# Placement of the first tile's field-spreading steps within the ScalarE loop that saves the field products

A Trainium2 kernel in raw Bass, reviewed for correctness before it was run.

## The reference

~~~python
import numpy as np
import jax
import jax.numpy as jnp
def _softmax(x, axis=-1):
    return jax.nn.softmax(x, axis=axis)
def _gelu(x):
    return jax.nn.gelu(x, approximate=True)
def _silu(x):
    return jax.nn.silu(x)
def _sigmoid(x):
    return jax.nn.sigmoid(x)
def _layernorm(x, axis=-1, eps=1e-05):
    m = jnp.mean(x, axis=axis, keepdims=True)
    v = jnp.var(x, axis=axis, keepdims=True)
    return (x - m) / jnp.sqrt(v + eps)
def _scatter_add(tgt, idx, src, axis=0):
    return tgt.at[idx].add(src)
def _segment_sum(src, seg, n):
    return jax.ops.segment_sum(src, seg, n)
kernel_name = 'mk_dlrm_tower_d1_rec_r8_7ae8a9'
def setup_inputs(seed: int=0):
    np.random.seed(seed)
    _w = jnp.asarray
    def _rec_inputs():
        import jax
        import jax.numpy as jnp
        _tk = jax.random.key(seed)
        dense_ctx = jax.random.normal(jax.random.fold_in(_tk, 190), (512, 16), jnp.float32)
        ids = jnp.stack([jax.random.randint(jax.random.fold_in(_tk, 200 + f), (512,), 0, v, jnp.int32) for f, v in enumerate([1250, 1000, 1000, 12500, 12500, 125000, 12500, 125000, 1250, 1000, 1000, 1000, 125000, 125000, 12500, 1250, 1000, 125000, 1000, 1000, 1000, 125000, 12500, 125000, 12500, 12500])], axis=1)
        tbl_0 = 0.05 * jax.random.normal(jax.random.fold_in(_tk, 500 + 0), (1250, 32), jnp.float32)
        tbl_1 = 0.05 * jax.random.normal(jax.random.fold_in(_tk, 500 + 1), (1000, 32), jnp.float32)
        tbl_2 = 0.05 * jax.random.normal(jax.random.fold_in(_tk, 500 + 2), (1000, 32), jnp.float32)
        tbl_3 = 0.05 * jax.random.normal(jax.random.fold_in(_tk, 500 + 3), (12500, 32), jnp.float32)
        tbl_4 = 0.05 * jax.random.normal(jax.random.fold_in(_tk, 500 + 4), (12500, 32), jnp.float32)
        tbl_5 = 0.05 * jax.random.normal(jax.random.fold_in(_tk, 500 + 5), (125000, 32), jnp.float32)
        tbl_6 = 0.05 * jax.random.normal(jax.random.fold_in(_tk, 500 + 6), (12500, 32), jnp.float32)
        tbl_7 = 0.05 * jax.random.normal(jax.random.fold_in(_tk, 500 + 7), (125000, 32), jnp.float32)
        tbl_8 = 0.05 * jax.random.normal(jax.random.fold_in(_tk, 500 + 8), (1250, 32), jnp.float32)
        tbl_9 = 0.05 * jax.random.normal(jax.random.fold_in(_tk, 500 + 9), (1000, 32), jnp.float32)
        tbl_10 = 0.05 * jax.random.normal(jax.random.fold_in(_tk, 500 + 10), (1000, 32), jnp.float32)
        tbl_11 = 0.05 * jax.random.normal(jax.random.fold_in(_tk, 500 + 11), (1000, 32), jnp.float32)
        tbl_12 = 0.05 * jax.random.normal(jax.random.fold_in(_tk, 500 + 12), (125000, 32), jnp.float32)
        tbl_13 = 0.05 * jax.random.normal(jax.random.fold_in(_tk, 500 + 13), (125000, 32), jnp.float32)
        tbl_14 = 0.05 * jax.random.normal(jax.random.fold_in(_tk, 500 + 14), (12500, 32), jnp.float32)
        tbl_15 = 0.05 * jax.random.normal(jax.random.fold_in(_tk, 500 + 15), (1250, 32), jnp.float32)
        tbl_16 = 0.05 * jax.random.normal(jax.random.fold_in(_tk, 500 + 16), (1000, 32), jnp.float32)
        tbl_17 = 0.05 * jax.random.normal(jax.random.fold_in(_tk, 500 + 17), (125000, 32), jnp.float32)
        tbl_18 = 0.05 * jax.random.normal(jax.random.fold_in(_tk, 500 + 18), (1000, 32), jnp.float32)
        tbl_19 = 0.05 * jax.random.normal(jax.random.fold_in(_tk, 500 + 19), (1000, 32), jnp.float32)
        tbl_20 = 0.05 * jax.random.normal(jax.random.fold_in(_tk, 500 + 20), (1000, 32), jnp.float32)
        tbl_21 = 0.05 * jax.random.normal(jax.random.fold_in(_tk, 500 + 21), (125000, 32), jnp.float32)
        tbl_22 = 0.05 * jax.random.normal(jax.random.fold_in(_tk, 500 + 22), (12500, 32), jnp.float32)
        tbl_23 = 0.05 * jax.random.normal(jax.random.fold_in(_tk, 500 + 23), (125000, 32), jnp.float32)
        tbl_24 = 0.05 * jax.random.normal(jax.random.fold_in(_tk, 500 + 24), (12500, 32), jnp.float32)
        tbl_25 = 0.05 * jax.random.normal(jax.random.fold_in(_tk, 500 + 25), (12500, 32), jnp.float32)
        _rk = jax.random.fold_in(_tk, 7)
        W_top1 = 0.0606339 * jax.random.normal(jax.random.fold_in(_tk, 801), (272, 512), jnp.float32)
        W_top2 = 0.0441942 * jax.random.normal(jax.random.fold_in(_tk, 802), (512, 256), jnp.float32)
        W_top3 = 0.0625 * jax.random.normal(jax.random.fold_in(_tk, 803), (256, 1), jnp.float32)
        b_top1 = jnp.zeros((512,), jnp.float32)
        b_top2 = jnp.zeros((256,), jnp.float32)
        return (dense_ctx, ids, tbl_0, tbl_1, tbl_2, tbl_3, tbl_4, tbl_5, tbl_6, tbl_7, tbl_8, tbl_9, tbl_10, tbl_11, tbl_12, tbl_13, tbl_14, tbl_15, tbl_16, tbl_17, tbl_18, tbl_19, tbl_20, tbl_21, tbl_22, tbl_23, tbl_24, tbl_25, W_top1, b_top1, W_top2, b_top2, W_top3)
    dense_ctx, ids, tbl_0, tbl_1, tbl_2, tbl_3, tbl_4, tbl_5, tbl_6, tbl_7, tbl_8, tbl_9, tbl_10, tbl_11, tbl_12, tbl_13, tbl_14, tbl_15, tbl_16, tbl_17, tbl_18, tbl_19, tbl_20, tbl_21, tbl_22, tbl_23, tbl_24, tbl_25, W_top1, b_top1, W_top2, b_top2, W_top3 = _rec_inputs()
    def _L0_rec_setup():
        import jax, jax.numpy as jnp
        import numpy as np
        M_FIELDS = 26
        H1 = 128
        H2 = 128
        BATCH = 256
        EMB_K = 32
        def _cin_layer(x_prev, x0, W, b):
            return jnp.einsum('bik,bjk,hij->bhk', x_prev, x0, W) + b[None, :, None]
        key = jax.random.key(seed)
        k0, k1, k2, k3, k4 = jax.random.split(key, 5)
        inputs = jax.random.normal(k0, (BATCH, M_FIELDS, EMB_K), dtype=jnp.float32)
        W1 = jax.random.normal(k1, (H1, M_FIELDS, M_FIELDS), dtype=jnp.float32) * 0.05
        b1 = jax.random.normal(k2, (H1,), dtype=jnp.float32) * 0.05
        W2 = jax.random.normal(k3, (H2, H1, M_FIELDS), dtype=jnp.float32) * 0.05
        b2 = jax.random.normal(k4, (H2,), dtype=jnp.float32) * 0.05
        return {'inputs': inputs, 'W1': W1, 'b1': b1, 'W2': W2, 'b2': b2}
    _L0_rec_all = _L0_rec_setup()
    _L0_rec_in = {k: v for k, v in _L0_rec_all.items() if k in ('W1', 'b1', 'W2', 'b2')}
    del _L0_rec_all
    return {'dense_ctx': dense_ctx, 'ids': ids, 'tbl_0': tbl_0, 'tbl_1': tbl_1, 'tbl_2': tbl_2, 'tbl_3': tbl_3, 'tbl_4': tbl_4, 'tbl_5': tbl_5, 'tbl_6': tbl_6, 'tbl_7': tbl_7, 'tbl_8': tbl_8, 'tbl_9': tbl_9, 'tbl_10': tbl_10, 'tbl_11': tbl_11, 'tbl_12': tbl_12, 'tbl_13': tbl_13, 'tbl_14': tbl_14, 'tbl_15': tbl_15, 'tbl_16': tbl_16, 'tbl_17': tbl_17, 'tbl_18': tbl_18, 'tbl_19': tbl_19, 'tbl_20': tbl_20, 'tbl_21': tbl_21, 'tbl_22': tbl_22, 'tbl_23': tbl_23, 'tbl_24': tbl_24, 'tbl_25': tbl_25, 'W_top1': W_top1, 'b_top1': b_top1, 'W_top2': W_top2, 'b_top2': b_top2, 'W_top3': W_top3, 'L0_rec_W1': _L0_rec_in['W1'], 'L0_rec_b1': _L0_rec_in['b1'], 'L0_rec_W2': _L0_rec_in['W2'], 'L0_rec_b2': _L0_rec_in['b2']}
def reference(dense_ctx, ids, tbl_0, tbl_1, tbl_2, tbl_3, tbl_4, tbl_5, tbl_6, tbl_7, tbl_8, tbl_9, tbl_10, tbl_11, tbl_12, tbl_13, tbl_14, tbl_15, tbl_16, tbl_17, tbl_18, tbl_19, tbl_20, tbl_21, tbl_22, tbl_23, tbl_24, tbl_25, W_top1, b_top1, W_top2, b_top2, W_top3, L0_rec_W1, L0_rec_b1, L0_rec_W2, L0_rec_b2):
    import jax
    import jax.numpy as jnp
    def _L0_rec_ref(inputs, W1, b1, W2, b2):
        import jax, jax.numpy as jnp
        import numpy as np
        M_FIELDS = 26
        H1 = 128
        H2 = 128
        BATCH = 256
        EMB_K = 32
        def _cin_layer(x_prev, x0, W, b):
            return jnp.einsum('bik,bjk,hij->bhk', x_prev, x0, W) + b[None, :, None]
        x1 = _cin_layer(inputs, inputs, W1, b1)
        x2 = _cin_layer(x1, inputs, W2, b2)
        res = jnp.concatenate([x1, x2], axis=1)
        return jnp.sum(res, axis=-1)
    e = jnp.stack([tbl_0[ids[:, 0]], tbl_1[ids[:, 1]], tbl_2[ids[:, 2]], tbl_3[ids[:, 3]], tbl_4[ids[:, 4]], tbl_5[ids[:, 5]], tbl_6[ids[:, 6]], tbl_7[ids[:, 7]], tbl_8[ids[:, 8]], tbl_9[ids[:, 9]], tbl_10[ids[:, 10]], tbl_11[ids[:, 11]], tbl_12[ids[:, 12]], tbl_13[ids[:, 13]], tbl_14[ids[:, 14]], tbl_15[ids[:, 15]], tbl_16[ids[:, 16]], tbl_17[ids[:, 17]], tbl_18[ids[:, 18]], tbl_19[ids[:, 19]], tbl_20[ids[:, 20]], tbl_21[ids[:, 21]], tbl_22[ids[:, 22]], tbl_23[ids[:, 23]], tbl_24[ids[:, 24]], tbl_25[ids[:, 25]]], axis=1)
    z = _L0_rec_ref(e, L0_rec_W1, L0_rec_b1, L0_rec_W2, L0_rec_b2)
    z = z.reshape(z.shape[0], -1)
    h = jnp.concatenate([z, dense_ctx], axis=1)
    h = jnp.maximum(h @ W_top1 + b_top1, 0.0)
    h = jnp.maximum(h @ W_top2 + b_top2, 0.0)
    y = h @ W_top3
    return y
_drawn_inputs = setup_inputs
def setup_inputs(seed=0):
    import zlib
    import numpy as np
    out = dict(_drawn_inputs(seed))
    spreads = {'b_top1': (0.0, 2.0), 'b_top2': (0.0, 0.8)}
    factors = {'tbl_0': 8.0,
     'tbl_1': 8.0,
     'tbl_2': 8.0,
     'tbl_3': 8.0,
     'tbl_4': 8.0,
     'tbl_5': 8.0,
     'tbl_6': 8.0,
     'tbl_7': 8.0,
     'tbl_8': 8.0,
     'tbl_9': 8.0,
     'tbl_10': 8.0,
     'tbl_11': 8.0,
     'tbl_12': 8.0,
     'tbl_13': 8.0,
     'tbl_14': 8.0,
     'tbl_15': 8.0,
     'tbl_16': 8.0,
     'tbl_17': 8.0,
     'tbl_18': 8.0,
     'tbl_19': 8.0,
     'tbl_20': 8.0,
     'tbl_21': 7.701,
     'tbl_22': 8.0,
     'tbl_23': 8.0,
     'tbl_24': 8.0,
     'tbl_25': 8.0,
     'L0_rec_W1': 8.0,
     'L0_rec_W2': 4.119,
     'dense_ctx': 5.77}
    for name, (base, spread) in spreads.items():
        noise = np.random.default_rng([zlib.crc32(name.encode()), seed]).standard_normal(out[name].shape)
        drawn = base * np.exp(spread * noise) if base else spread * noise
        out[name] = jnp.asarray(drawn.astype(out[name].dtype))
    for name, factor in factors.items():
        out[name] = (out[name] * factor).astype(out[name].dtype)
    return out
~~~

## The kernel before

This version deadlocked:

~~~text
DeadlockException: Deadlock detected!
simulate(): machine quiescent with 23 timeline(s) still parked — deadlock:
  core 0 I-1459: parked on DeviceAcquire { device: Engine { engine: PE, component: WAIT_STAGE }, role: OTHER, parts: DeviceParts { mask: 65535, mode: 0 } }
  core 0 I-1459: parked on SemWait { wait: SyncWait { sync_type: semaphore, id: 158, ant_name: Some("f_saved"), wait_mode: sem_ge_imm, wait_value: Some(10), wait_reg: None }, receive_overhead_ns: 29 }
  core 0 I-1461: parked on DeviceAcquire { device: Engine { engine: PE, component: WAIT_STAGE }, role: OTHER, parts: DeviceParts { mask: 65535, mode: 0 } }
  core 0 I-1463: parked on DeviceAcquire { device: Engine { engine: PE, component: WAIT_STAGE }, role: OTHER, parts: DeviceParts { mask: 65535, mode: 0 } }
  core 0 I-1465: parked on DeviceAcquire { device: Engine { engine: PE, component: WAIT_STAGE }, role: OTHER, parts: DeviceParts { mask: 65535, mode: 0 } }
  core 0 I-2197: parked on SemWait { wait: SyncWait { sync_type: semaphore, id: 96, ant_name: Some("barrier_Pool_Activation_PE_DVE_SP_gather"), wait_mode: sem_ge_imm, wait_value: Some(4), wait_reg: None }, receive_overhead_ns: 8 }
  core 0 I-462: parked on SemWait { wait: SyncWait { sync_type: semaphore, id: 168, ant_name: Some("et_ready"), wait_mode: sem_ge_imm, wait_value: Some(1), wait_reg: None }, receive_overhead_ns: 4 }
[cut]
~~~

Parts that the change does not touch are left out, as marked.

~~~python
import concourse.bass as bass
from concourse import mybir
from contextlib import ExitStack
P = 128
BATCH, FIELDS, EMB, HID = 512, 26, 32, 128
DENSE, TOP1, TOP2 = 16, 512, 256
TILES = BATCH // P
QUADS = P // EMB
STEPS = P // QUADS
def tri(m):
    return m * (m + 1) // 2
A, CUT = 14, 9
NB = FIELDS - A
AA0, BB0 = 1, 1 + tri(CUT)
ROWS0 = BB0 + tri(NB)
MID = tri(A) - tri(CUT)
ROWS1 = MID + A
PAIRS = ROWS0 + ROWS1
HALF = 64
SINGLES0, SINGLES1 = FIELDS + 1, FIELDS - CUT + 1
COLS = FIELDS + 2
SHORT = 5
LONG = SINGLES0 - SHORT
NEW = 6
SLOTS = SINGLES0 + NEW
UPPER = SHORT + NEW
Z1_ONE, Z1_MIX = 0, SLOTS
WSLOTS = SLOTS + 2
MIX = [(A, A + 8), (A + 8, FIELDS)]
MIX_ROWS = [8 * A, (NB - 8) * A + MID]
TOP = FIELDS - SHORT
BELOW = TOP - A
NM = A - CUT
MM, LM = ROWS0, ROWS0 + tri(NM)
XU = ROWS0 + MID
SQ = XU + NB * A
TRI = SQ + SHORT * BELOW
FW0, FW = SQ, TRI + tri(BELOW)
HIGH = BB0 + tri(SHORT)
KEPT = BB0
FIRST, STRIDE, LOOK, RUN = 1, 9, 2, 2
LOOKUPS = [FIRST + STRIDE * i + r for i in range(LOOK) for r in range(RUN)]
NL = len(LOOKUPS)
VOCAB, WAYS = 1000, 4
VP = VOCAB // (2 * WAYS)
GROUPS = [(0, 9), (9, 14), (21, 26), (16, 21), (14, 16)]
NG = len(GROUPS)
TURN = 4
TURNS = STEPS // TURN
# ... lines 50 to 62 left out
def program(nc, ids, tables, dense, W1, b1, W2, b2, Wt1, bt1, Wt2, bt2, Wt3, y):
    f32, i32, bf16 = mybir.dt.float32, mybir.dt.int32, mybir.dt.bfloat16
    ALU, ACT = mybir.AluOpType, mybir.ActivationFunctionType
    ctx = ExitStack()
    with ctx:
        def sb(name, shape, dt=f32):
            return ctx.enter_context(nc.sbuf_tensor(name, shape, dt))
        def ps(name):
            return ctx.enter_context(nc.psum_tensor(name, [P, 512], f32))
        def sem(name):
            return ctx.enter_context(nc.semaphore(name))
# ... lines 74 to 77 left out
        DIAG = STEPS * COLS * QUADS
        FK = FW - KEPT
        region1 = sb("region1", [P, max(FIELDS * FK, STEPS * PAIRS + DIAG)])
        F = region1[:, 0:FIELDS * FK].rearrange("p (j n) -> p j n", n=FK)
# ... lines 82 to 88 left out
        WT = region2[:, :].rearrange("p (s h) -> p s h", h=P)
# ... lines 90 to 95 left out
        T = region3[:, :].rearrange("p (i s n) -> p i s n", i=2, n=P)
# ... lines 97 to 110 left out
        L = sb("L", [P, NB + 1, P])
        gmix = sb("gmix", [P, 2, P])
        w1 = sb("w1", [P, FIELDS, FIELDS])
        S = sb("S", [P, FW])
# ... lines 115 to 131 left out
        p_over, p_rows = [p_t[0][0], p_w, p_x, p_w], [p_t[0][1], p_z2, p_h1, p_z2]
        ids_in, w1_in, w2_in, b1_in, small_in, dense_in, top_in = map(
            sem, ("ids_in", "w1_in", "w2_in", "b1_in", "small_in", "dense_in", "top_in"))
        field_in = [[sem(f"field_in{t}_{g}") for g in range(NG)] for t in range(TILES)]
        ident_zero, ident_ready = sem("ident_zero"), sem("ident_ready")
        diag_zero = [sem("diag_zero0"), sem("diag_zero1")]
        static_ready = [sem("static_ready0"), sem("static_ready1")]
        table_in, wsym_zero = sem("table_in"), sem("wsym_zero")
        count_made, count_ready, split, way_ready, over_ready, which_ready, ident_b_ready = map(
            sem, ("count_made", "count_ready", "split", "way_ready", "over_ready", "which_ready", "ident_b_ready"))
        over_done, hot_ready, look_done, chosen_ready, rows_ready = map(
            sem, ("over_done", "hot_ready", "look_done", "chosen_ready", "rows_ready"))
        constants, diag0_zero = sem("constants"), sem("diag0_zero")
        dense_t, dense_saved = sem("dense_t"), sem("dense_saved")
        w2t_done, w2t_saved = sem("w2t_done"), sem("w2t_saved")
        s_sum, s_diag, s_ready, s_ready_dve = sem("s_sum"), sem("s_diag"), sem("s_ready"), sem("s_ready_dve")
        f_done, f_saved = sem("f_done"), sem("f_saved")
        high_two, mid_first, high_first, low_first, wsym_z1, wsym_ready = map(
            sem, ("high_two", "mid_first", "high_first", "low_first", "wsym_z1", "wsym_ready"))
        wt_done = sem("wt_done")
        wt_saved = [sem("wt_saved_act"), sem("wt_saved_dve")]
        et_ready, pairs_ready, diag_ready = map(sem, ("et_ready", "pairs_ready", "diag_ready"))
        t_done = [sem("t0_done"), sem("t1_done")]
        t_saved = [sem("t0_saved"), sem("t1_saved")]
        mix_in = [sem(f"mix_in{t}") for t in range(TILES)]
        z1_done, z2_done, z_saved = map(sem, ("z1_done", "z2_done", "z_saved"))
        h1_done, h1_saved, h2_done, h2_saved, y_done, y_saved = map(
            sem, ("h1_done", "h1_saved", "h2_done", "h2_saved", "y_done", "y_saved"))
        h1_saved_dve, h2_saved_dve = sem("h1_saved_dve"), sem("h2_saved_dve")
        bias_ready, out_done = sem("bias_ready"), sem("out_done")
        W2T = [(max(c - 4, 0), c) for c in range(FIELDS, 0, -4)]
        WT_BANKS = -(-WSLOTS // 4)
        SMALL = 4
        MOVES = 3
        LAST = TILES - 1
        def f_count(j):
            return FIELDS - j
        def h1_sum(c):
            bank = (p_h1, p_w)[c // 2]
            return bank[:, c % 2 * P:(c % 2 + 1) * P]
        def h2_sum(c):
            return p_x[:, P:2 * P] if c == 0 else p_z2[:, P:2 * P]
        def gathered(g):
            return [f for f in range(*GROUPS[g]) if f not in LOOKUPS]
        def columns(k):
            return slice(k * TURN * QUADS, (k + 1) * TURN * QUADS)
        block = ctx.enter_context(nc.Block())
        @block.sync
        def _(sp):
            sp.dma_start(idx[:, :, :], ids.rearrange("(p t) f -> p t f", t=TILES)).then_inc(ids_in, 16)
            sp.dma_start(region2[:, 0:HID * FIELDS], W2.rearrange("h i j -> h (i j)")).then_inc(w2_in, 16)
            sp.wait_ge(w2_in, 16)
            sp.wait_ge(table_in, 16 * NL)
            sp.dma_start(bias[:, 0:1], b1.unsqueeze(1), allow_slow_non_contiguous=True).then_inc(small_in, 16)
            sp.dma_start(bias[:, 1:2], b2.unsqueeze(1), allow_slow_non_contiguous=True).then_inc(small_in, 16)
            sp.dma_start(bias[:, 2:6], bt1.rearrange("(c p) -> p c", p=P),
                         allow_slow_non_contiguous=True).then_inc(small_in, 16)
            sp.dma_start(bias[:, 6:8], bt2.rearrange("(c p) -> p c", p=P),
                         allow_slow_non_contiguous=True).then_inc(small_in, 16)
            sp.dma_start(wt1[:, :, :], Wt1[0:2 * P, :].rearrange("(c p) n -> p c n", p=P)).then_inc(top_in, 16)
            sp.dma_start(wt1d[:, :], Wt1[2 * P:2 * P + DENSE, :]).then_inc(top_in, 16)
            sp.dma_start(wt2[:, :, :], Wt2.rearrange("(c p) n -> p c n", p=P)).then_inc(top_in, 16)
            sp.dma_start(wt3[:, :], Wt3.rearrange("(c p) o -> p (c o)", p=P),
                         allow_slow_non_contiguous=True).then_inc(top_in, 16)
            for t in range(TILES):
                sp.wait_ge(t_saved[1], TURNS * (t + 1))
                if t:
                    sp.wait_ge(z1_done, t)
                for part, (c0, c1) in enumerate(MIX):
                    sp.dma_start(gmix[0:(c1 - c0) * A, part, :],
                                 L[MID:ROWS1, c0 - A:c1 - A, :]).then_inc(mix_in[t], 16)
                sp.dma_start(gmix[MIX_ROWS[1] - MID:MIX_ROWS[1], 1, :], L[0:MID, NB, :]).then_inc(mix_in[t], 16)
            sp.wait_ge(y_saved, TILES)
            sp.dma_start(y.rearrange("b o -> o b"), yrow[:, :, :, :].rearrange("o q s t -> o (q s t)")
                         ).then_inc(out_done, 16)
            sp.wait_ge(out_done, 16)
        @block.gpsimd
        def _(pool):
            nc.gpsimd.memset(ident[:, :], 0.0).then_inc(ident_zero, 1)
            pool.wait_ge(ident_zero, 1)
            nc.gpsimd.affine_select(out=ident[:, :], in_=ident[:, :], compare_op=ALU.not_equal, fill=1.0,
                                    base=0, pattern=[[-1, P]], channel_multiplier=1).then_inc(ident_ready, 1)
            nc.gpsimd.iota(count_i[:, 0:2], [[1, 2]], base=0, channel_multiplier=2).then_inc(count_made, 1)
            nc.gpsimd.iota(count_i[:, 2:2 + WAYS], [[1, WAYS]], base=0, channel_multiplier=0).then_inc(count_made, 1)
            pool.wait_ge(ids_in, 16)
            for t in range(TILES):
                for g in range(NG):
                    for f in gathered(g):
                        pool.indirect_dma_start(
                            rows[:, t, f * EMB:(f + 1) * EMB], None, tables[f],
                            bass.IndirectOffsetOnAxis(ap=idx[:, t, f:f + 1], axis=0),
                        ).then_inc(field_in[t][g], 16)
        @block.scalar
        def _(act):
            act.dma_start(w1[:, :, :], W1).then_inc(w1_in, 16)
            act.dma_start(S[:, 0:1], b1.unsqueeze(1), allow_slow_non_contiguous=True).then_inc(b1_in, 16)
            for i, f in enumerate(LOOKUPS):
                act.dma_start(table[0:VP, i, :, :], tables[f].rearrange("(p g c) k -> p g (c k)", g=2, c=WAYS)
                              ).then_inc(table_in, 16)
            act.dma_start(dense_rows[:, :, :], dense.rearrange("(p t) d -> p t d", t=TILES)).then_inc(dense_in, 16)
            act.wait_ge(constants, 2)
            nc.scalar.copy(e_diag[0][:, :, :, :].rearrange("p s q j -> p (s q j)"),
                           zero_one[:, 0:1].to_broadcast([P, DIAG])).then_inc(diag0_zero, 1)
            nc.scalar.copy(pairs[0][:, :, 0], zero_one[:, 1:2].to_broadcast([P, STEPS]))
            act.wait_ge(diag0_zero, 1)
            for q in range(QUADS):
                part = slice(q * EMB, (q + 1) * EMB)
                last = nc.scalar.copy(e_diag[0][part, :, q, 0:COLS:COLS - 1],
                                      zero_one[part, 1:2].unsqueeze(2).to_broadcast([EMB, STEPS, 2]))
            last.then_inc(static_ready[0], 1)
            def spread(t, g):
                f0, f1 = GROUPS[g]
                act.wait_ge(et_ready, NG * t + g + 1)
                if g == 0:
                    if t < 2:
                        act.wait_ge(static_ready[t], 1)
                    else:
                        act.wait_ge(t_done[1], TURNS * (t - 1))
                if f0 < A:
                    nc.scalar.copy(pairs[t % 2][:, :, ROWS0 + MID + f0:ROWS0 + MID + f1], eT[:, :, f0:f1])
                for q in range(QUADS):
                    part = slice(q * EMB, (q + 1) * EMB)
                    last = nc.scalar.copy(e_diag[t % 2][part, :, q, slot(f0):slot(f1)], eT[part, :, f0:f1])
                last.then_inc(diag_ready, 1)
            def save_first(t, k):
                n, bank = TURNS * t + k, p_t[0][k % 2]
                cols = columns(k)
                act.wait_ge(t_done[0], n + 1)
                sums = bank[:, 0:TURN * SINGLES0 * QUADS].rearrange("p (b q s) -> p s b q", b=TURN, q=QUADS)
                nc.scalar.copy(T[0:ROWS0, t % 2, 0:LONG, cols].rearrange("p s (b q) -> p s b q", q=QUADS),
                               sums[0:ROWS0, 0:LONG, :, :])
                nc.scalar.copy(T[0:HALF, t % 2, LONG:SINGLES0, cols].rearrange("p s (b q) -> p s b q", q=QUADS),
                               sums[0:HALF, LONG:SINGLES0, :, :]).then_inc(t_saved[0], 1)
            def save_z(t):
                act.wait_ge(bias_ready, 1)
                if t:
                    act.wait_ge(h1_done, 2 * t)
                act.wait_ge(z2_done, t + 1)
                nc.scalar.activation(z[:, 1, :], p_z2[:, 0:P], ACT.Identity, bias=bias_k[:, 1:2]).then_inc(z_saved, 1)
                act.wait_ge(z1_done, t + 1)
                nc.scalar.activation(z[:, 0, :], p_x[:, 0:P], ACT.Identity, bias=bias_k[:, 0:1]).then_inc(z_saved, 1)
            def save_h1(t):
                if t:
                    act.wait_ge(h2_done, t)
                act.wait_ge(h1_done, 2 * t + 1)
                for c in range(TOP1 // P // (2 if t == LAST else 1)):
                    if c == 2:
                        act.wait_ge(h1_done, 2 * t + 2)
                    nc.scalar.activation(h1[:, c, :], h1_sum(c), ACT.Relu, bias=bias[:, 2 + c:3 + c]
                                         ).then_inc(h1_saved, 1)
            def save_h2(t):
                act.wait_ge(h2_done, t + 1)
                if t:
                    act.wait_ge(y_done, t)
                for c in range(TOP2 // P // (2 if t == LAST else 1)):
                    last = nc.scalar.activation(h2[:, c, :], h2_sum(c), ACT.Relu, bias=bias[:, 6 + c:7 + c])
                last.then_inc(h2_saved, 1)
            def save_y(t):
                act.wait_ge(y_done, t + 1)
                nc.scalar.copy(yrow[0:1, :, :, t], p_x[0:1, 0:P].rearrange("o (s q) -> o q s", q=QUADS)).then_inc(y_saved, 1)
            act.wait_ge(s_diag, 1)
            for b in range(CUT):
                nc.scalar.copy(S[:, AA0 + tri(b):AA0 + tri(b) + b + 1], pair_sum[:, b, 0:b + 1])
            for m in range(CUT, A):
                nc.scalar.copy(S[:, MM + mm_row(m):MM + mm_row(m) + A - m], pair_sum[:, m, m:A])
            nc.scalar.copy(S[:, LM:XU].rearrange("p (m l) -> p m l", l=CUT), pair_sum[:, CUT:A, 0:CUT])
            nc.scalar.copy(S[:, XU:SQ].rearrange("p (u a) -> p u a", a=A), pair_sum[:, A:FIELDS, 0:A]).then_inc(s_ready, 1)
            for i, (j0, j1) in enumerate(W2T):
                n = j1 - j0
                act.wait_ge(w2t_done, i + 1)
                nc.scalar.copy(w2T[:, j0:j1, :],
                               p_w2[i % 4][:, 0:n * P].rearrange("p (j h) -> p j h", h=P)).then_inc(w2t_saved, 1)
            act.wait_ge(dense_t, 1)
            nc.scalar.copy(denseT[0:DENSE, :, :, :],
                           p_x[0:DENSE, :].rearrange("d (t q s) -> d t s q", t=TILES, q=QUADS)).then_inc(dense_saved, 1)
            def z1_weights():
                act.wait_ge(s_ready, 1)
                act.wait_ge(s_ready_dve, 1)
                nc.scalar.copy(wsym[:, Z1_ONE, 1:ROWS0], S[:, 1:ROWS0])
                for part, (c0, c1) in enumerate(MIX):
                    nc.scalar.copy(
                        wsym[:, Z1_MIX + part, 0:(c1 - c0) * A].rearrange("p (a c) -> p a c", c=c1 - c0),
                        S[:, XU:SQ].rearrange("p (u a) -> p a u", a=A)[:, :, c0 - A:c1 - A])
                nc.scalar.copy(wsym[:, Z1_MIX + 1, MIX_ROWS[1] - MID:MIX_ROWS[1]], S[:, MM:XU]).then_inc(wsym_z1, 1)
            def save_f(j):
                bank = p_f[f_count(j + 1) % 4]
                act.wait_ge(f_done, f_count(j))
                own = BB0 if j < A else ROWS0 if j < TOP else HIGH
                nc.scalar.copy(wsym[:, slot(j), 0:own], bank[:, 0:own])
                if j >= CUT:
                    (_, _, s, half), = mid_cols(j, j + 1)
                    nc.scalar.copy(wsym[:, s, half:half + MID], bank[:, MM:XU])
                if j >= A:
                    nc.scalar.copy(wsym[:, slot(0):slot(A), bb_row(j)], bank[:, XU + (j - A) * A:XU + (j - A + 1) * A])
                c0, c1 = (KEPT if j < A else XU), (FW if j >= TOP else FW0)
                nc.scalar.copy(F[:, j, c0 - KEPT:c1 - KEPT], bank[:, c0:c1]).then_inc(f_saved, 1)
            for j in reversed(range(FIELDS)):
                save_f(j)
                if j == 20:
                    z1_weights()
                if j == 17:
                    spread(0, 0)
                if j == 9:
                    spread(0, 1)
                if j == 3:
                    spread(0, 2)
            spread(0, 3)
            spread(0, 4)
            def save_second(t, k, engine_copy):
                bank = p_t[1][k % 2]
                cols = columns(k)
                sums = bank[:, 0:TURN * SINGLES1 * QUADS].rearrange("p (b q s) -> p s b q", b=TURN, q=QUADS)
                engine_copy(L[0:ROWS1, :, cols].rearrange("p s (b q) -> p s b q", q=QUADS),
                            sums[0:ROWS1, A - CUT:SINGLES1, :, :])
                engine_copy(T[0:HALF, t % 2, SINGLES0:SLOTS, cols].rearrange("p s (b q) -> p s b q", q=QUADS),
                            sums[0:HALF, 0:NEW, :, :])
                return engine_copy(T[HALF:P, t % 2, LONG:SLOTS, cols].rearrange("p s (b q) -> p s b q", q=QUADS),
                                   sums[0:HALF, NEW:NEW + UPPER, :, :])
            for k in range(TURNS):
                save_first(0, k)
                act.wait_ge(t_done[1], k + 1)
                save_second(0, k, nc.scalar.copy).then_inc(t_saved[1], 1)
            for i in range(0, WT_BANKS, 2):
                n = min(4, WSLOTS - 4 * i)
                act.wait_ge(wt_done, i + 1)
                nc.scalar.copy(WT[0:ROWS0, 4 * i:4 * i + n, :],
                               p_wt[0][0:ROWS0, 0:n * P].rearrange("p (s h) -> p s h", h=P)).then_inc(wt_saved[0], 1)
            for t in range(1, TILES):
                for g in range(NG):
                    spread(t, g)
                save_z(t - 1)
                save_h1(t - 1)
                save_h2(t - 1)
                save_y(t - 1)
                for k in range(TURNS):
                    save_first(t, k)
            save_z(LAST)
            save_h1(LAST)
            save_h2(LAST)
            save_y(LAST)
        @block.vector
        def _(dve):
            nc.vector.memset(zero_one[:, 0:1], 0.0).then_inc(constants, 1)
            nc.vector.memset(zero_one[:, 1:2], 1.0).then_inc(constants, 1)
            nc.vector.memset(wsym[:, Z1_ONE, 0:1], 0.0)
            nc.vector.memset(wsym[:, slot(TOP):SINGLES0, HIGH:HALF], 0.0)
            nc.vector.memset(wsym[:, SINGLES0:SLOTS, MID:HALF], 0.0).then_inc(wsym_zero, 1)
            dve.wait_ge(ident_ready, 1)
            nc.vector.tensor_copy(ident_b[:, :], ident[:, :]).then_inc(ident_b_ready, 1)
            dve.wait_ge(count_made, 2)
            nc.vector.tensor_copy(count[:, :], count_i[:, :]).then_inc(count_ready, 1)
            def statics(n):
                nc.vector.memset(e_diag[n][:, :, :, :], 0.0).then_inc(diag_zero[n], 1)
                nc.vector.memset(pairs[n][:, :, 0:1], 1.0)
                dve.wait_ge(diag_zero[n], 1)
                for q in range(QUADS):
                    last = nc.vector.memset(e_diag[n][q * EMB:(q + 1) * EMB, :, q, 0:COLS:COLS - 1], 1.0)
                last.then_inc(static_ready[n], 1)
            def split_rows():
                dve.wait_ge(ids_in, 16)
                for i in range(LOOK):
                    ids_of = idx[:, :, FIRST + STRIDE * i:FIRST + STRIDE * i + RUN]
                    nc.vector.tensor_scalar(over_i[:, :, RUN * i:RUN * (i + 1)], ids_of, WAYS.bit_length() - 1, None,
                                            ALU.logical_shift_right).then_inc(split, 1)
                    nc.vector.tensor_scalar(way_i[:, :, RUN * i:RUN * (i + 1)], ids_of, WAYS - 1, None,
                                            ALU.bitwise_and).then_inc(split, 1)
                dve.wait_ge(split, 2 * LOOK)
                nc.vector.tensor_copy(over[:, :, :], over_i[:, :, :]).then_inc(over_ready, 1)
                nc.vector.tensor_copy(way[:, :, :], way_i[:, :, :]).then_inc(way_ready, 1)
                dve.wait_ge(way_ready, 1)
                dve.wait_ge(count_ready, 1)
                nc.vector.tensor_tensor(
                    which[:, :, :, :].rearrange("p t i c -> p (t i) c"),
                    way[:, :, :].rearrange("p t i -> p (t i)").unsqueeze(2).to_broadcast([P, TILES * NL, WAYS]),
                    count[:, 2:2 + WAYS].unsqueeze(1).to_broadcast([P, TILES * NL, WAYS]),
                    ALU.is_equal).then_inc(which_ready, 1)
            def one_hot(t):
                dve.wait_ge(over_done, t + 1)
                if t >= 2:
                    dve.wait_ge(look_done, t - 1)
                for g in (0, 1):
                    nc.vector.tensor_scalar(hot[0:VP, t % 2, g, :], p_over[t][0:VP, 0:NL * P],
                                            count[0:VP, g:g + 1], None, ALU.is_equal).then_inc(hot_ready, 1)
            def choose(t):
                dve.wait_ge(look_done, t + 1)
                if t:
                    dve.wait_ge(rows_ready, t)
                nc.vector.tensor_tensor(
                    chosen[:, :, :, :].rearrange("p i c k -> p (i c) k"),
                    p_rows[t][:, 0:NL * WAYS * EMB].rearrange("p (ic k) -> p ic k", k=EMB),
                    which[:, t, :, :].rearrange("p i c -> p (i c)").unsqueeze(2).to_broadcast([P, NL * WAYS, EMB]),
                    ALU.mult).then_inc(chosen_ready, 1)
                dve.wait_ge(chosen_ready, t + 1)
                for i in range(LOOK):
                    f = FIRST + STRIDE * i
                    last = nc.vector.tensor_reduce(
                        rows[:, t, f * EMB:(f + RUN) * EMB].rearrange("p (f k) -> p f k", k=EMB),
                        chosen[:, RUN * i:RUN * (i + 1), :, :].rearrange("p i c k -> p i k c"),
                        mybir.AxisListType.X, ALU.add)
                last.then_inc(rows_ready, 1)
            def first_weights():
                dve.wait_ge(w1_in, 16)
                nc.vector.tensor_tensor(pair_sum[:, :, :], w1[:, :, :], w1[:, :, :].rearrange("p l m -> p m l"), ALU.add
                                        ).then_inc(s_sum, 1)
                dve.wait_ge(s_sum, 1)
                nc.vector.tensor_copy(pair_sum[:, :, :].rearrange("p l m -> p (l m)")[:, ::FIELDS + 1],
                                      w1[:, :, :].rearrange("p l m -> p (l m)")[:, ::FIELDS + 1]).then_inc(s_diag, 1)
                dve.wait_ge(s_diag, 1)
                for u in range(A, FIELDS):
                    nc.vector.tensor_copy(S[:, bb_row(u):bb_row(u) + FIELDS - u], pair_sum[:, u, u:FIELDS])
                nc.vector.tensor_copy(S[:, SQ:TRI].rearrange("p (x u) -> p x u", u=BELOW), pair_sum[:, TOP:FIELDS, A:TOP])
                for y in range(A, TOP):
                    last = nc.vector.tensor_copy(S[:, TRI + tri(y - A):TRI + tri(y - A) + y - A + 1],
                                                 pair_sum[:, y, A:y + 1])
                last.then_inc(s_ready_dve, 1)
            first_weights()
            split_rows()
            dve.wait_ge(which_ready, 1)
            def rows_to_columns(t, g):
                f0, f1 = GROUPS[g]
                dve.wait_ge(field_in[t][g], 16 * len(gathered(g)))
                dve.wait_ge(rows_ready, t + 1)
                if t and g == 0:
                    dve.wait_ge(diag_ready, NG * t)
                nc.vector.transpose(eT[:, :, f0:f1].rearrange("p b f -> p f b"),
                                    rows[:, t, f0 * EMB:f1 * EMB].rearrange("p (f k) -> p f k", k=EMB)
                                    ).then_inc(et_ready, 1)
            def products(t, g):
                f0, f1 = GROUPS[g]
                dve.wait_ge(et_ready, NG * t + g + 1)
                if t >= 2 and g == 0:
                    dve.wait_ge(t_done[1], TURNS * (t - 1))
                for m in range(f0, f1) if f0 < A else reversed(range(f0, f1)):
                    if m < CUT:
                        parts = [(AA0 + tri(m), 0, m + 1)]
                    elif m < A:
                        parts = [(MM + mm_row(m), m, A), (LM + (m - CUT) * CUT, 0, CUT)]
                    else:
                        parts = [(bb_row(m), m, FIELDS)]
                    for r, a0, a1 in parts:
                        last = nc.vector.tensor_tensor(
                            pairs[t % 2][:, :, r:r + a1 - a0], eT[:, :, a0:a1],
                            eT[:, :, m:m + 1].to_broadcast([P, STEPS, a1 - a0]), ALU.mult)
                last.then_inc(pairs_ready, 1)
            def group(t, g):
                rows_to_columns(t, g)
                products(t, g)
            def f_of(j0, j1, c0, c1):
                return F[:, j0:j1, c0 - KEPT:c1 - KEPT]
            def x_of(j0, j1):
                return f_of(j0, j1, XU, SQ).rearrange("p j (u a) -> p j u a", a=A)
            def add(dst, src):
                return nc.vector.tensor_tensor(dst, dst, src, ALU.add)
            def high_pairs(m):
                dve.wait_ge(f_saved, f_count(m))
                return nc.vector.tensor_tensor(
                    wsym[:, slot(0):slot(A), bb_row(m) + 1:bb_row(m) + FIELDS - m],
                    x_of(m, m + 1)[:, 0, m + 1 - A:NB, :].rearrange("p y a -> p a y"),
                    x_of(m + 1, FIELDS)[:, :, m - A, :].rearrange("p y a -> p a y"), ALU.add).then_inc(high_two, 1)
            def top_fields():
                dve.wait_ge(f_saved, f_count(A))
                square = f_of(TOP, FIELDS, SQ, TRI).rearrange("p j (x z) -> p j x z", z=BELOW)
                for j in range(TOP, FIELDS):
                    last = add(wsym[:, slot(A):slot(TOP), bb_row(j):bb_row(j) + FIELDS - j],
                               square[:, j - TOP, j - TOP:SHORT, :].rearrange("p x z -> p z x"))
                for y in range(A, TOP):
                    r = bb_row(y) - y
                    c = TRI + tri(y - A)
                    last = add(wsym[:, slot(A):slot(y + 1), r + TOP:r + FIELDS],
                               f_of(TOP, FIELDS, c, c + y - A + 1).rearrange("p j z -> p z j"))
                last.then_inc(high_first, 1)
            def top_pairs():
                dve.wait_ge(high_first, 1)
                square = f_of(TOP, FIELDS, SQ, TRI).rearrange("p j (x z) -> p j x z", z=BELOW)
                for y in range(TOP, FIELDS - 1):
                    add(wsym[:, slot(A):slot(TOP), bb_row(y) + 1:bb_row(y) + FIELDS - y],
                        square[:, y + 1 - TOP:SHORT, y - TOP, :].rearrange("p j z -> p z j"))
            def high_slots(c0, c1, row, n):
                return [(slice(u0 - A, u1 - A), wsym[:, s:s + u1 - u0, half + row:half + row + n])
                        for u0, u1, s, half in mid_cols(c0, c1)]
            def middle_low(fields):
                for us, dst in high_slots(A, FIELDS, LM - MM, NM * CUT):
                    if fields == "middle":
                        src = x_of(CUT, A)[:, :, us, 0:CUT].rearrange("p m u l -> p u m l")
                    else:
                        src = x_of(0, CUT)[:, :, us, CUT:A].rearrange("p l u m -> p u m l")
                    last = add(dst.rearrange("p u (m l) -> p u m l", l=CUT), src)
                return last
            def middle_first():
                dve.wait_ge(f_saved, f_count(CUT))
                for m in range(CUT, A):
                    for us, dst in high_slots(A, FIELDS, mm_row(m), A - m):
                        add(dst, x_of(m, m + 1)[:, 0, us, m:A])
                middle_low("middle").then_inc(mid_first, 1)
            def middle_second():
                dve.wait_ge(mid_first, 1)
                for m in range(CUT, A - 1):
                    for us, dst in high_slots(A, FIELDS, mm_row(m) + 1, A - 1 - m):
                        add(dst, x_of(m + 1, A)[:, :, us, m].rearrange("p m u -> p u m"))
            def low_pairs_first(b0, b1):
                dve.wait_ge(f_saved, f_count(b0))
                for b in reversed(range(b0, b1)):
                    rows_b = slice(AA0 + tri(b), AA0 + tri(b) + b + 1)
                    add(wsym[:, slot(A):slot(FIELDS), rows_b], x_of(b, b + 1)[:, 0, :, 0:b + 1])
                    last = add(wsym[:, slot(CUT):slot(A), rows_b],
# ... lines 537 to 779 left out
def kernel(**inputs):
# ... lines 781 to 785 left out
    def dram(name):
        a = np.ascontiguousarray(inputs[name])
        arrays[f"in_{name}"] = a
        return nc.dram_tensor(f"in_{name}", a.shape, mybir.dt.from_np(a.dtype), kind="ExternalInput").ap()
    y = nc.dram_tensor("out_y", (BATCH, 1), mybir.dt.float32, kind="ExternalOutput").ap()
# ... lines 791 to 796 left out
~~~

## The change

ScalarE saves the 26 field products, fields 25 down to 0, and between the saves spreads the first batch tile's transposed embeddings into the diagonal operand, one field group at a time. The change issues the first three spreads later: after fields 11, 6 and 2 instead of 17, 9 and 3. Each spread should then come after the saves that VectorE needs before it produces that group. The two engines can then feed each other in program order while the spreads still overlap the saves.

~~~diff
--- before.py
+++ after.py
@@ -328,13 +328,13 @@
             for j in reversed(range(FIELDS)):
                 save_f(j)
                 if j == 20:
                     z1_weights()
-                if j == 17:
+                if j == 11:
                     spread(0, 0)
-                if j == 9:
+                if j == 6:
                     spread(0, 1)
-                if j == 3:
+                if j == 2:
                     spread(0, 2)
             spread(0, 3)
             spread(0, 4)
             def save_second(t, k, engine_copy):
~~~

## The check

The check is the build for the chip, then a run in the instruction-level simulator with its race detector on. The run must end, and the outputs must be finite and agree with the reference within bounds. The ways it can end:

A. it passes
B. a data race: two accesses to the same memory (SBUF, PSUM or DRAM) that nothing orders, a PSUM bank conflict among them
C. a semaphore race: a wait that different increments can meet, or an increment or clear that is not ordered with a wait and can change what the wait sees
D. deadlock or hang: instructions wait on each other for ever, whether the build finds the cycle, the simulator stops, or the run times out
E. NaN or inf turns up in an output or on the way
F. wrong values: finite, but they differ from the reference by more than the check allows
G. a read of memory that was never written or still holds another tile's data, or an access out of bounds
H. the build refuses the kernel: no space, an operand or instruction that the hardware rules do not allow, or a check of the builder such as low-precision accumulation
I. the chip stops the program with an error

## The review, before the run

**The cycle in the report.** `save_f` runs for j = 25 down to 0 and raises `f_saved` once per field, so after field j the count is 26 − j. The old `spread(0, 0)` followed j == 17, at `f_saved` = 9. It is the parked I-462, waiting on `act.wait_ge(et_ready, NG * t + g + 1)` for 1.

TensorE is parked on `f_saved` >= 10, which fits four rotating banks in `p_f[f_count(j + 1) % 4]`: the 14th field needs ten saves. `et_ready` comes only from VectorE's `rows_to_columns`. ScalarE and VectorE each run their queue in order, as the Trainium skill's PSUM page says. So VectorE most likely stood at an `f_saved` wait above 9, ahead of `group(0, 0)`.

**The new counts.**
- `spread(0, 0)` follows j == 11, with 15 saves done.
- `spread(0, 1)` follows j == 6, with 20 done.
- `spread(0, 2)` follows j == 2, with 24 done.
- Groups 3 and 4 still follow all 26.

**VectorE thresholds that are visible.**
- `high_pairs(m)` waits for 26 − m, at most 12 for m down to `A`.
- `top_fields` waits for `f_count(A)` = 12.
- `middle_first` waits for `f_count(CUT)` = 17.
- `low_pairs_first(b0, b1)` waits for 26 − b0, from 18 up.

With 15 saves, everything in the high and top stages can finish before group 0. Group 1 can follow `middle_first`, or a low stage starting at field 6. Group 2 can follow a low stage starting at field 3 (23) or 2 (24). The cycle returns only if `group(0, 0)` sits behind a wait above 15, such as `middle_first` (17 > 15), if group 1 sits behind a wait above 20, or if group 2 sits behind 25 or 26. The order of these calls lies in the omitted lines. This is the place that deserves the least trust.

**TensorE.** At 15 saves it can issue through the 19th field. The four parked instructions have evenly spaced numbers, which fits consecutive field products. A lookup matmul hidden later in that stream could still hold `look_done`, then `rows_ready`, then `et_ready`. That would be a second cycle, and the text shown does not rule it out.

**The `z1_weights` call.** It stays at j == 20 and waits on `s_ready` and `s_ready_dve`. ScalarE's own earlier copies and VectorE's opening `first_weights` supply them. Safe.

**`diag_ready` and `et_ready`.** Both still rise five times per tile, and the spreads keep the order 0 to 4. A consumer's thresholds keep their meaning. Each `diag_ready` value now implies at least as many field saves as before, so no ordering through it is weakened.

**Buffers.** `eT` groups cover disjoint fields. It is overwritten for tile 1 only after `dve.wait_ge(diag_ready, NG * t)`. `e_diag[0]` is cleared and seeded by ScalarE, then guarded by `static_ready[0]`. In `pairs[0]`, ScalarE writes columns from `ROWS0 + MID`, apart from VectorE's product columns. `F` uses `region1`, and the moved spreads write tile 0's buffers; any overlay by tile 1's buffers is guarded by code this change does not move.

**PSUM.** `save_f` waits for `f_done` and releases the bank through `f_saved`. Spreads read only SBUF, so moving them creates no bank access. `FW` = 415 columns fits a 512-column bank.

**Lookups and gathers.** `VP` = 125, with id = 8p + 4g + c. The shift by two gives 2p + g and the mask gives c, matching the iota and the table view. Four lookups by 128 columns, and 4·4·32 = 512, both fit one bank. Group 0 gathers seven fields and group 1 three, and the waits use the same `gathered(g)` list.

**Numerics and reads.** No arithmetic changes. `spread` reads only the fields that its own `et_ready` count covers.

The three positions line up with the stage thresholds 12, 17–20 and 23–24, which supports a deliberate fit to VectorE's order. Code past the old stall has not been shown to run in this arrangement, so a later race or wrong value keeps some weight.

Chances: A 0.67, B 0.06, C 0.02, D 0.17, E 0.01, F 0.04, G 0.02, H 0.01, I 0.00.

Forecast: A.

## The result

The version produced NaN or inf.

~~~text
NonfiniteError: p_w has 2560 nan elements, 5.376344086021505%
~~~

## The repair

A later version passed the same check. Against the failing version:

~~~diff
--- before.py
+++ after.py
@@ -369,18 +369,19 @@
             save_h1(LAST)
             save_h2(LAST)
             save_y(LAST)
         @block.vector
         def _(dve):
             nc.vector.memset(zero_one[:, 0:1], 0.0).then_inc(constants, 1)
             nc.vector.memset(zero_one[:, 1:2], 1.0).then_inc(constants, 1)
             nc.vector.memset(wsym[:, Z1_ONE, 0:1], 0.0)
             nc.vector.memset(wsym[:, slot(TOP):SINGLES0, HIGH:HALF], 0.0)
+            nc.vector.memset(wsym[:, Z1_MIX:WSLOTS, min(MIX_ROWS):ROWS0], 0.0)
             nc.vector.memset(wsym[:, SINGLES0:SLOTS, MID:HALF], 0.0).then_inc(wsym_zero, 1)
             dve.wait_ge(ident_ready, 1)
             nc.vector.tensor_copy(ident_b[:, :], ident[:, :]).then_inc(ident_b_ready, 1)
             dve.wait_ge(count_made, 2)
             nc.vector.tensor_copy(count[:, :], count_i[:, :]).then_inc(count_ready, 1)
             def statics(n):
                 nc.vector.memset(e_diag[n][:, :, :, :], 0.0).then_inc(diag_zero[n], 1)
                 nc.vector.memset(pairs[n][:, :, 0:1], 1.0)
                 dve.wait_ge(diag_zero[n], 1)
~~~

## Why

**The fault.** Two slots of `wsym` have rows that no printed line writes, and those slots are then carried into `WT` at full height.

The constants give `A` = 14, `CUT` = 9, `NB` = 12, `MID` = 105 − 45 = 60, `BB0` = 46 and `ROWS0` = 46 + 78 = 124. `MIX_ROWS` is [112, 116], `Z1_MIX` is 33 and `WSLOTS` is 35.

`z1_weights` fills the mixed slots. For slot 33 it writes `wsym[:, Z1_MIX + part, 0:(c1 - c0) * A]`, which is columns 0 to 111. For slot 34 the same line writes 0 to 55, and `wsym[:, Z1_MIX + 1, MIX_ROWS[1] - MID:MIX_ROWS[1]]` writes 56 to 115. Columns 112 to 123 of slot 33 and 116 to 123 of slot 34 stay unwritten. The three `wsym` memsets that open VectorE's stream do not reach these slots. The simulator fills unwritten memory with NaN.

**How the message comes about.** ScalarE drains the transposed weights with `nc.scalar.copy(WT[0:ROWS0, 4 * i:4 * i + n, :]`, from `p_wt[0][0:ROWS0, 0:n * P]`. `WT_BANKS` is 9, so the last trip has i = 8 and `n = min(4, WSLOTS - 4 * i)` = 3. It takes slots 32, 33 and 34 as a view of 124 × 384 = 47616 elements.

A transpose turns each unwritten column into one row of 128 NaN values. There are 12 + 8 = 20 such rows, or 2560 elements. The ratio 2560/47616 is 5.376344 %, the number in the message. A single transposed slot of 124 × 128 would give another percentage, so the check most likely fired on this copy's read.

**What the change did.** It neither made nor touched these lines; the earlier version has the same gap. That version stopped in the deadlock with `spread(0, 0)` still waiting. In ScalarE's order the `WT` loop comes after all five spreads of tile 0 and all of that tile's `save_first` and `save_second` calls. If the check fired on that copy, the new positions carried the run past the old stall, and the next fault showed itself.

**The repair.** It is one line, `nc.vector.memset(wsym[:, Z1_MIX:WSLOTS, min(MIX_ROWS):ROWS0], 0.0)`. It zeroes columns 112 to 123 of slots 33 and 34, which covers all 20 missing columns.

Four of its columns, 112 to 115 of slot 34, are written again by `z1_weights`. That write comes later: the memset stands ahead of `first_weights` in VectorE's stream, `first_weights` raises `s_ready_dve`, and `z1_weights` waits with `act.wait_ge(s_ready_dve, 1)`. The memset also precedes the one that carries `wsym_zero`. The spread positions are not touched, and the repaired version passed.

**Cure or silence.** The line gives the rows a defined value. Whether any product ever used them is not settled, because the matmuls that read `WT` are left out. The printed DMAs fill `gmix` only up to rows 112 and 116, the same heights. This suggests padding that is carried along but not multiplied. In that case draining only the filled rows of these two slots should also do; not run.

The definition of `p_wt` is left out as well. That `p_wt[0]` is `p_w` is inferred from the matching numbers.

## On a chip

On a chip the 20 unwritten columns of `wsym` would hold whatever bytes SBUF had left there, the transposes would carry them into `WT` rows, and the NaN fill belongs to the simulator. Harm would follow if a later product uses those rows, and the matmuls on `WT` are not shown; the printed `gmix` fills stop at the same heights, so harmless padding is the likelier case. This rests on the code alone.

## The review in hindsight

The step that fell short, though its sentences hold as far as they go, is "**Numerics and reads.** No arithmetic changes. `spread` reads only the fields that its own `et_ready` count covers." It examined the reads of the moved calls only. It assumed that code beyond the old stall was sound in what it read, though no run had been shown past that point. The review said as much in "Code past the old stall has not been shown to run in this arrangement", but gave weight there to a race or wrong value and left E at 0.01.

The `z1_weights` paragraph ends in "Safe" after checking two semaphores, not how far the writes extend. The printed constants showed it: the writes end at 112 and 116, the `WT` copy takes `0:ROWS0` = 124, and the three opening `wsym` memsets miss slots 33 and 34. The transposes and some VectorE code are left out, so this was a strong suspicion to be had, not a proof.

The count of saves against VectorE's thresholds was sound: the repair leaves the spread positions alone and passes.

## What to carry to other kernels

When a change removes a deadlock, everything after the old stall may be running for the first time, so review that code as new, unchanged lines included. For each buffer drained at a uniform height, compare the extent written per slot with the extent read, and look for a memset on the difference. In a NaN report, divide the count by the fraction: the size of the view and the number of bad rows can point to the access and the slots.
